# A change to a kernel

A Trainium2 kernel in raw Bass for eight cores. Each change is traced through the code before it is run; then its result is given, and at the end why.

## The inputs

The reference program's inputs, by name, type and shape, before any split over the cores:

~~~text
L0_attn_x: float32 [32, 512, 256]
L0_attn_ln_w: float32 [256]
L0_attn_ln_b: float32 [256]
L0_attn_w_xproj: float32 [256, 192]
L0_attn_w_dt: float32 [64, 256]
L0_attn_b_dt: float32 [256]
L0_attn_A_log: float32 [256, 64]
L0_attn_Dp: float32 [256]
L0_attn_w_out: float32 [256, 256]
L0_ffn_Win: float32 [256, 64]
L0_ffn_bin_: float32 [64]
L0_ffn_W1: float32 [64, 16]
L0_ffn_b1: float32 [64, 16]
L0_ffn_W2: float32 [64, 16]
L0_ffn_b2: float32 [64]
L0_ffn_Wout: float32 [64, 256]
L0_ffn_bout: float32 [256]
~~~

## The kernel

This version passes the check below. Parts that the changes do not touch are left out, as marked.

~~~python
import concourse.bass as bass
from concourse import mybir
from contextlib import ExitStack
F32 = mybir.dt.float32
BF16 = mybir.dt.bfloat16
ALU = mybir.AluOpType
ACT = mybir.ActivationFunctionType
AX = mybir.AxisListType
class Signal:
    def __init__(self, handle, per_tile, tiles):
        self.handle, self.per_tile, self.tiles = handle, per_tile, tiles
class Step:
    setup = None
    def __init__(self, r):
        self.r = r
    def of(self, signal, tile, count=None):
        per = signal.per_tile
        value = min(per * (self.r + tile) + (per if count is None else count), per * signal.tiles)
        return (signal.handle, value) if value > 0 else (self.setup.handle, 1)
def build(nc, x, per_row, x_proj, dt_proj, out_proj, bout, out, NS, M, INNER):
    TOKENS, D = x.shape
    P = 128
    H2 = D // P
    RANK = dt_proj.shape[0] - 1
    SEQ = 512
    TILES = TOKENS // P
    TC = 64
    CHUNKS = TOKENS // TC
    SEQ_TILES = SEQ // P
    G = 4
    QD = P // G
    QT = TC // G
    PARTS = 3 * H2
    TERMS = 3 * PARTS
    W = TC + 1
    UNITS = 8
    UC = P // UNITS
    NK = INNER // 2
    EPS = 1e-5
    WEIGHT_LOADS = 4
    LEAD, LAG = 3, 2
    RING = 5
    C_RING = 4
    STATS_X, NORM_X, TURN_LN, SCALE_X = 0, 3, 6, 6
    PROJECT_DT_B, PROJECT_C, SUM_DT, TAKE_T = 12, 14, 15, 15
    EXP_T, SUM_U, LN_U, RECIP_U, TURN_DX_FIRST, TURN_DX = 0, 1, 2, 3, 4, 9
    FIRST_INPUTS = (3, 3, 4, 5, 7, 9, 11, 12)
    Y_TURN, PLACE_C = 2, 3
    MIX, ADD_X = (14, 15), 14
    LAST_Y_PARTS, LAST_Y_SUM = 2, (8, 11)
    LAST_Y, LAST_MIX, LAST_TILE = 4, 6, {7: (0, 1), 8: (2, 3), 10: (4, 5)}
    NORM_X1, TURN_X1, COPY_X1, SUM_S, HIDDEN = 0, 3, 3, 4, (4, 5, 6, 7)
    SUM_G, BIAS_G, SUM_F, ADD_X1 = (8, 9), 9, 10, 10
    assert H2 * NS == P and H2 * M == P and UC * TC == 1024
    ctx = ExitStack()
    with ctx:
        def sb(name, shape, dt=F32):
            return ctx.enter_context(nc.sbuf_tensor(name, shape, dt))
        def sig(name, per_tile=1):
            return Signal(ctx.enter_context(nc.semaphore(name)), per_tile, TILES)
        delta_dram = nc.dram_tensor("delta_parts", (TILES, PARTS, P * P), BF16, kind="Internal").ap()
        dx_dram = nc.dram_tensor("dx_parts", (TILES, PARTS, P * P), BF16, kind="Internal").ap()
        b_dram = nc.dram_tensor("b_parts", (TILES, PARTS, P * P), BF16, kind="Internal").ap()
        a_dram = nc.dram_tensor("a_parts", (1, PARTS, P * P), BF16, kind="Internal").ap()
        state = sb("state", [P, 2, P, W])
        decay = sb("decay", [P, 4, UC, W])
        a_rows = sb("a_rows", [P, QD, P], BF16)
        b_rows = sb("b_rows", [P, 2, QT, P], BF16)
        delta_rows = sb("delta_rows", [P, 2, G, QD // 2, TC], BF16)
        dx_rows = sb("dx_rows", [P, 2, G, QT, P], BF16)
        c_cols = sb("c_cols", [P, 2, TC, 32])
        x_in = sb("x_in", [P, D])
        x_ln = sb("x_ln", [P, D])
        x_hat = sb("x_hat", [P, D])
        xn_t = sb("xn_t", [P, 2, H2, P])
        xd_t = sb("xd_t", [P, RING, H2, P])
        sp_t = sb("sp_t", [P, H2, P])
        sp_ln = sb("sp_ln", [P, H2, P])
        sp_e = sb("sp_e", [P, H2, P])
        sp_u = sb("sp_u", [P, H2, P])
        sp_c = sb("sp_c", [P, H2, P])
        sp_r = sb("sp_r", [P, H2, P])
        delta_parts = sb("delta_parts_sb", [P, 3, H2, P], BF16)
        dx_parts = sb("dx_parts_sb", [P, H2, 3, P], BF16)
        b_parts = sb("b_parts_sb", [P, 3, H2, P], BF16)
        c_t = sb("c_t", [P, C_RING, P])
        dtr_t = sb("dtr_t", [RANK + 1, P])
        y_tok = sb("y_tok", [P, P])
        z_t = sb("z_t", [P, H2, P])
        x_res = sb("x_res", [P, D])
        x1 = sb("x1", [P, D])
        x1_ln = sb("x1_ln", [P, D])
        x1_t = sb("x1_t", [P, H2, P])
        hidden = sb("hidden", [P, NK, P])
        g_t = sb("g_t", [P, P])
        y_out = sb("y_out", [P, D])
        stats = sb("stats", [P, 3, 6])
        moments = sb("moments", [P, 3, 2])
        rstd = sb("rstd", [P, 3, 2])
        x_rec = sb("x_rec", [P, 1])
        wdt_sb = sb("wdt_sb", [RANK + 1, D])
        bout_sb = sb("bout_sb", [1, D])
        ones_row = sb("ones_row", [1, P])
        ident = sb("ident", [P, P])
        minus_ident = sb("minus_ident", [P, P], BF16)
        w2_diag = sb("w2_diag", [P, NK, M])
        g_bias = sb("g_bias", [P, 1])
        hidden_bias = sb("hidden_bias", [P, NK])
        def parts_of(packed, shapes):
            views, at = [], 0
            for a, b in shapes:
                views.append(packed[:, at:at + a * b].rearrange("p (a b) -> p a b", a=a))
                at += a * b
            assert at == packed.shape[1]
            return views
# ... lines 116 to 121 left out
        wout_sb, win_sb, fout_sb = parts_of(out_proj_sb, ((H2, D), (H2, P), (1, D)))
        minus_half = sb("minus_half", [P, 2])
        def ps(name, shape):
            return ctx.enter_context(nc.psum_tensor(name, shape, F32))
        exponent_ps = ps("exponent_ps", [P, 1024])
        input_ps = ps("input_ps", [P, 1024])
        y_ps = ps("y_ps", [P, 512])
        tr_ps = ps("tr_ps", [P, 512])
        proj_ps = ps("proj_ps", [P, 512])
        post_ps = ps("post_ps", [P, 512])
        (per_row_loaded, weights_loaded, ident_zeroed, ident_made, rows_zeroed, a_rows_zeroed, c_zeroed,
         setup_dve, setup_act, setup_done, a_split, a_written, a_loaded, ffn_setup, ffn_biased, diag_made,
         ffn_ready) = (
            sig(name, 0) for name in (
                "per_row_loaded", "weights_loaded", "ident_zeroed", "ident_made", "rows_zeroed", "a_rows_zeroed",
                "c_zeroed", "setup_dve", "setup_act", "setup_done", "a_split", "a_written", "a_loaded", "ffn_setup",
                "ffn_biased", "diag_made", "ffn_ready"))
        exponent_filled = sig("exponent_filled", 16)
        decay_made = sig("decay_made", 16)
        input_filled = sig("input_filled", 16)
        input_placed = sig("input_placed", 16)
        scanned = sig("scanned", 16)
        carried = sig("carried", 4)
        c_placed = sig("c_placed", 4)
        y_summed = sig("y_summed", 2)
        y_copied = sig("y_copied", 2)
        y_turned = sig("y_turned", 2)
        z_made = sig("z_made", 2)
        b_written = sig("b_written", 64)
        delta_written = sig("delta_written", 32)
# ... lines 152 to 159 left out
        xn_made = sig("xn_made", 4)
# ... lines 161 to 176 left out
        mixed = sig("mixed")
# ... lines 178 to 189 left out
        def is_tile(j):
            return 0 <= j < TILES
        def is_chunk(c):
            return 0 <= c < CHUNKS
        def slot_before(st, k, s):
            if s > 0:
                return st, k, s - 1
            return (st, 0, UNITS - 1) if k else (Step(st.r - 1), 1, UNITS - 1)
        def first_chunk(st, k):
            return 2 * st.r + k + 1 == 0
        def first_input_ps(s):
            return exponent_ps if s % 2 == 0 else input_ps
        def last_chunk(st, k):
            return 2 * st.r + k == CHUNKS - 1
        def exponent_of(st, k, s):
            return input_ps if last_chunk(st, k) and s % 2 else exponent_ps
        def first_units(st, slot):
            return [u for u in range(UNITS) if st.r == -1 and FIRST_INPUTS[u] == slot]
        def y_slot(st, k, after):
            return UNITS * k + after if st.r < TILES or k == 0 else LAST_Y + after // 2
        def mix_slot(st, h):
            return MIX[h] if st.r < TILES else LAST_MIX
        def add_x_slot(st):
            return ADD_X if st.r < TILES else LAST_MIX
        def post_of(st, tile):
            return post_ps if st.r + tile < TILES - 1 else input_ps[:, 512:]
        def x1_of(st, tile):
            return x1 if st.r + tile < TILES - 1 else x_in
        def run_finish(finish, st, slot):
            if st.r > TILES and slot in sum(LAST_TILE.values(), ()):
                return
            finish(st, slot)
            for s in LAST_TILE.get(slot, ()) if st.r == TILES else ():
                finish(Step(TILES + 1), s)
        def run_steps(step):
            for i in range(-LEAD, TILES + LAG):
                step(Step(i))
        def every_part_thrice(dram):
            return dram.unsqueeze(1).broadcast_to([PARTS, 3, dram.shape[1]])
        def all_parts_thrice(dram):
            return dram.unsqueeze(0).broadcast_to([3, PARTS, dram.shape[1]])
        def token_group(dram, g):
            return dram[:, g * 2 * QT * P:(g + 1) * 2 * QT * P].rearrange("r (q c) -> q r c", c=P)
        OLD = LEAD - 1
        def softplus_rest_of_u(eng, st):
            eng.wait_ge(*st.of(u_made, OLD))
            eng.scalar_tensor_tensor(sp_c[:, :, :], sp_u[:, :, :], 1.0, sp_e[:, :, :], ALU.subtract, ALU.subtract)\
               .then_inc(softplus_steps.handle, 1)
# ... lines 238 to 248 left out
        def split(eng, st, rest, parts, signal):
            eng.tensor_copy(parts[0], rest).then_inc(signal.handle, 1)
            eng.wait_ge(*st.of(signal, OLD, 1))
            eng.tensor_tensor(rest, rest, parts[0], ALU.subtract).then_inc(signal.handle, 1)
            eng.wait_ge(*st.of(signal, OLD, 2))
            eng.tensor_copy(parts[1], rest).then_inc(signal.handle, 1)
            eng.wait_ge(*st.of(signal, OLD, 3))
            eng.tensor_tensor(parts[2], rest, parts[1], ALU.subtract).then_inc(signal.handle, 1)
        def split_delta(eng, st):
            eng.wait_ge(*st.of(softplus_steps, OLD))
            eng.wait_ge(*st.of(delta_written, OLD - 1))
            split(eng, st, sp_t[:, :, :], [delta_parts[:, a, :, :] for a in range(3)], delta_split)
        def dx_slot(st):
            return TURN_DX_FIRST if st.r + OLD == 0 else TURN_DX
        def dx_in_psum(h=None):
            if h is None:
                return proj_ps[:, 0:D].rearrange("p (h g q) -> p h q g", h=H2, g=G)
            return proj_ps[:, h * P:(h + 1) * P]
        def b_in_psum():
            return proj_ps[:, P:P + NS]
# ... lines 269 to 271 left out
        def _(sp):
            sp.dma_start(x_in[:, :], x[0:P, :]).then_inc(x_loaded.handle, 16)
            sp.dma_start(per_row_sb[:, :], per_row).then_inc(per_row_loaded.handle, 16)
            loads = [sp.dma_start(dst, src).then_inc(weights_loaded.handle, 16) for dst, src in (
                (x_proj_sb[:, :], x_proj), (wdt_sb[:, :], dt_proj), (out_proj_sb[:, :], out_proj),
                (bout_sb[:, :], bout))]
# ... lines 278 to 289 left out
            def load_delta(st, k, half):
                if not is_chunk(2 * st.r + k):
                    return
                sp.wait_ge(*st.of(exponent_filled, 0, 8 * (k - 1) + 4 * (half + 1)))
                for g in range(G):
                    lo = k * P * TC + (g * QD + half * (QD // 2)) * TC
                    sp.dma_start(delta_rows[32 * g:32 * g + TERMS, half, g, :, :].rearrange("p q t -> p (q t)"),
                                 every_part_thrice(delta_dram[st.r, :, lo:lo + QD // 2 * TC])
                                 ).then_inc(delta_loaded[half].handle, 16)
# ... lines 299 to 318 left out
            def write_b(st):
                sp.wait_ge(*st.of(b_split, 2))
                for g in range(G):
                    sp.dma_start(token_group(b_dram[st.r + 2], g),
                                 b_parts[g:P:G, :, :, :].rearrange("p a h c -> p (a h) c")
                                 ).then_inc(b_written.handle, 16)
            def write_delta(st):
                sp.wait_ge(*st.of(delta_split, 2))
                for k in range(2):
                    sp.dma_start(
                        delta_dram[st.r + 2, :, k * P * TC:(k + 1) * P * TC].rearrange("r (p t) -> p r t", t=TC),
                        delta_parts[:, :, :, k * TC:(k + 1) * TC].rearrange("p a h t -> p (a h) t")
                    ).then_inc(delta_written.handle, 16)
            def write_dx(st):
                sp.wait_ge(*st.of(dx_split, 2))
                for g in range(G):
                    sp.dma_start(token_group(dx_dram[st.r + 2], g),
                                 dx_parts[g:P:G, :, :, :].rearrange("p h a c -> p (h a) c")
                                 ).then_inc(dx_written.handle, 16)
            def load_x(tile):
                sp.dma_start(x_in[:, :], x[tile * P:(tile + 1) * P, :]).then_inc(x_loaded.handle, 16)
            def step(st):
                r = st.r
                first = r == -1
                load_delta(st, 1, 0)
                if first:
                    sp.wait_ge(rows_zeroed.handle, 1)
                else:
                    load_b(st, 0)
                load_dx(st, 0)
                if first:
                    sp.wait_ge(*st.of(delta_written, 1))
                    for half in range(2):
                        load_delta(Step(0), 0, half)
                load_delta(st, 1, 1)
                if is_tile(r + LEAD + 1):
                    sp.wait_ge(*st.of(normed, LEAD, 1))
                    load_x(r + LEAD + 1)
                if r == -LEAD:
                    load_a()
                    write_b(Step(-2))
                if is_tile(r - 1):
                    sp.wait_ge(*st.of(x1_steps, -2, 1))
                    sp.dma_start(x_res[:, :], x[(r - 1) * P:r * P, :]).then_inc(res_loaded.handle, 16)
                load_b(st, 1)
                load_dx(st, 1)
                if is_tile(r - 2):
                    sp.wait_ge(*st.of(out_made, -2))
                    sp.dma_start(out[(r - 2) * P:(r - 1) * P, :], y_out[:, :]).then_inc(out_stored.handle, 16)
                if not first:
                    sp.wait_ge(*st.of(delta_written, 1))
                    load_delta(Step(r + 1), 0, 0)
                if r == -2:
                    load_b(Step(-1), 0)
                    write_dx(st)
                    write_delta(st)
                elif is_tile(r + 2):
                    write_dx(st)
                    write_delta(st)
                if r > -LEAD and is_tile(r + LEAD):
                    write_b(Step(r + 1))
                if not first:
                    load_delta(Step(r + 1), 0, 1)
            run_steps(step)
# ... lines 383 to 385 left out
        def _(pe):
            mm = pe.matmul
            pe.wait_ge(setup_done.handle, 1)
            pe.wait_ge(weights_loaded.handle, 16 * WEIGHT_LOADS)
            def exponent(st, k, s):
                pe.wait_ge(*st.of(decay_made, 0, 8 * k + s - (1 if last_chunk(st, k) and s > 0 else 0)))
                if last_chunk(st, k) and s == 1:
                    pe.wait_ge(*st.of(input_placed, 0))
                if st.r == 0 and k == 0 and s == 0:
                    pe.wait_ge(*st.of(input_placed, 0, 8))
                if s % 4 == 0:
                    pe.wait_ge(*st.of(delta_loaded[s // 4], 0, 64 * (k + 1)))
                for q in range(4 * s, 4 * s + 4):
                    last = mm(exponent_of(st, k, s)[:, (q % 4) * G * TC:(q % 4 + 1) * G * TC], a_rows[:, q, :],
                              delta_rows[:, s // 4, :, q % (QD // 2), :], start=True, stop=True)
                last.then_inc(exponent_filled.handle, 1)
            def scan_input(st, k, s):
                kn = (k + 1) % 2
                filled = first_input_ps(s) if first_chunk(st, k) else input_ps
                pe.wait_ge(*st.of(input_placed, 0, 8 * (k + 1) + s - (1 if first_chunk(st, k) else 0)))
                if s == 0:
                    pe.wait_ge(*st.of(rows_loaded[kn], k))
                for n in range(2):
                    q = 2 * s + n
                    last = mm(filled[:, n * 512:(n + 1) * 512], b_rows[:, kn, q, :],
                              dx_rows[:, kn, :, q, :], start=True, stop=True)
                last.then_inc(input_filled.handle, 1)
            def last_y_sum(st, part):
                units, channels = UNITS // LAST_Y_PARTS, P // LAST_Y_PARTS
                ch = slice(part * channels, (part + 1) * channels)
                pe.wait_ge(*st.of(c_placed, 0))
                pe.wait_ge(*st.of(decay_made, 0))
                pe.wait_ge(*st.of(scanned, 0, UNITS + (part + 1) * units))
                for q in range(QT):
                    for g in range(G):
                        t = QT * g + q
                        last = mm(input_ps[32 * g:32 * g + 32, ch], c_cols[:, 1, t, :], state[:, 1, ch, 1 + G * q + g],
                                  start=(q == 0), stop=(q == QT - 1))
                if part == LAST_Y_PARTS - 1:
                    last.then_inc(y_summed.handle, 1)
            def turn_y(st, k):
                pe.wait_ge(*st.of(y_copied, 0, k - 1))
                if k == 0:
                    pe.wait_ge(*st.of(t_taken, LEAD - 1))
                else:
                    pe.wait_ge(*st.of(xn_made, LEAD))
                pe.transpose(tr_ps[:, 0:P], y_tok[:, :], ident[:, :]).then_inc(y_turned.handle, 1)
            def y_sum(st, k, s):
                kp = (k + 1) % 2
                if s == 0:
                    pe.wait_ge(*st.of(c_placed, 0, 2 * k))
                    pe.wait_ge(*st.of(y_copied, 0, k - 1))
                    pe.wait_ge(*st.of(scanned, 0, 8 * k))
                for n in range(2):
                    for g in range(G):
                        t = QT * g + 2 * s + n
                        last = mm(y_ps[32 * g:32 * g + 32, 0:P], c_cols[:, kp, t, :], state[:, kp, :, 1 + G * (2 * s + n) + g],
                                  start=(s == 0 and n == 0), stop=(s == UNITS - 1 and n == 1))
                if s == UNITS - 1:
                    last.then_inc(y_summed.handle, 1)
            def step(st):
                r = st.r
                if r == 0:
                    pe.wait_ge(a_loaded.handle, 16 * G)
                if r == LAG:
                    pe.wait_ge(ffn_ready.handle, 1)
                for k in range(2):
                    for s in range(UNITS):
                        if is_chunk(2 * r + k):
                            exponent(st, k, s)
                        before, kb, sb = slot_before(st, k, s)
                        if is_chunk(2 * before.r + kb - 1) and before.r < TILES:
                            y_sum(before, kb, sb)
                        for part in range(LAST_Y_PARTS):
                            if UNITS * (2 * r + k) + s == LAST_Y_SUM[part] + UNITS * (CHUNKS - 1):
                                last_y_sum(Step(TILES - 1), part)
                        if is_chunk(2 * before.r + kb + 1) and not first_chunk(before, kb):
                            scan_input(before, kb, sb)
                        for c in range(2):
                            if UNITS * k + s == y_slot(st, c, Y_TURN) and is_chunk(2 * r + c - 2):
                                turn_y(st, c)
                        for unit in first_units(st, UNITS * k + s):
                            scan_input(st, 1, unit)
                        prepare(st, UNITS * k + s)
                        run_finish(finish, st, UNITS * k + s)
            def prepare(st, slot):
                r = st.r
                if slot == TURN_LN and is_tile(r + LEAD):
                    pe.wait_ge(*st.of(normed, LEAD))
                    pe.wait_ge(*st.of(z_made, 0, -1))
                    pe.wait_ge(*st.of(t_taken, LEAD - 1))
                    for h in range(H2):
                        pe.transpose(tr_ps[:, h * P:(h + 1) * P], x_ln[:, h * P:(h + 1) * P], ident[:, :])
                    for h in range(H2):
                        last = pe.transpose(tr_ps[:, (2 + h) * P:(3 + h) * P], x_hat[:, h * P:(h + 1) * P],
                                            ident[:, :])
                    last.then_inc(x_turned.handle, 1)
                if slot == PROJECT_DT_B and is_tile(r + LEAD):
                    pe.wait_ge(*st.of(xn_made, LEAD))
                    pe.wait_ge(*st.of(dx_split, LEAD - 1))
                    for h in range(H2):
                        last = mm(proj_ps[0:RANK, 0:P], wx_sb[:, h, 0:RANK], xn_t[:, (r + LEAD) % 2, h, :],
                                  start=(h == 0), stop=(h == H2 - 1))
                    for h in range(H2):
                        last = mm(proj_ps[:, P:P + NS], xn_t[:, (r + LEAD) % 2, h, :], wx_sb[:, h, RANK:RANK + NS],
                                  start=(h == 0), stop=(h == H2 - 1))
                    last.then_inc(projected.handle, 1)
                for a in range(2):
                    if slot == PROJECT_DT_B + 1 + a and is_tile(r + LEAD):
                        pe.wait_ge(*st.of(b_split, LEAD, a + 1))
                        mm(b_in_psum(), minus_ident[:, :], b_parts[:, a, 0, 0:NS], start=False, stop=True,
                           skip_group_check=True)\
                            .then_inc(b_rest.handle, 1)
                if slot == PROJECT_C and is_tile(r + LEAD):
                    for h in range(H2):
                        last = mm(proj_ps[:, 2 * P:3 * P], wc_sb[:, h, :], xn_t[:, (r + LEAD) % 2, h, :],
                                  start=(h == 0), stop=(h == H2 - 1))
                    last.then_inc(projected.handle, 1)
                if slot == SUM_DT and is_tile(r + LEAD):
                    pe.wait_ge(*st.of(proj_copied, LEAD, 1))
                    pe.wait_ge(*st.of(z_made, 0, 0))
                    for h in range(H2):
                        last = mm(tr_ps[:, h * P:(h + 1) * P], wdt_sb[:, h * P:(h + 1) * P], dtr_t[:, :],
                                  start=True, stop=True)
                    last.then_inc(dt_summed.handle, 1)
                for a in range(2):
                    if is_tile(r + OLD) and slot == dx_slot(st) + 1 + a:
                        pe.wait_ge(*st.of(dx_split, OLD, a + 1))
                        for h in range(H2):
                            last = mm(dx_in_psum(h), minus_ident[:, :],
                                      dx_parts[:, h, a, :].rearrange("p (q g) -> p g q", g=G), start=False,
                                      stop=True, skip_group_check=True)
                        last.then_inc(dx_rest.handle, 1)
                if is_tile(r + OLD) and slot == dx_slot(st):
                    pe.wait_ge(*st.of(softplus_steps, LEAD - 1))
                    pe.wait_ge(*st.of(proj_copied, LEAD - 1))
                    for h in range(H2):
                        last = mm(dx_in_psum(h), sp_e[:, h, :], ident[:, :], start=(h == 0), stop=True, is_transpose=True,
                                  skip_group_check=True)
                    last.then_inc(dx_turned.handle, 1)
            def finish(st, slot):
                r = st.r
                for h in range(H2):
                    if slot == mix_slot(st, h) and is_tile(r - 1):
                        pe.wait_ge(*st.of(z_made, -1))
                        if r < TILES:
                            pe.wait_ge(*st.of(out_made, -2))
# ... lines 533 to 551 left out
                if slot in SUM_G:
# ... lines 553 to 555 left out
                    for n in range(at, at + part):
                        half = n % 2
                        last = mm(post[half * M:(half + 1) * M, 2 * P:3 * P], w2_diag[:, n, :], hidden[:, n, :],
                                  start=(n < 2), stop=(n >= NK - 2))
                    if slot == SUM_G[-1]:
                        last.then_inc(g_summed.handle, 1)
                if slot == SUM_F:
                    pe.wait_ge(*st.of(g_made, -2))
                    mm(post[:, 0:D], g_t[:, :], fout_sb[:, 0, :], start=True, stop=False)
                    mm(post[:, 0:D], ones_row[:, :], bout_sb[:, :], start=False, stop=True)\
                        .then_inc(f_summed.handle, 1)
            run_steps(step)
        @block.scalar
        def _(act):
# ... lines 570 to 573 left out
            def place_input(st, k, s, filled):
                act.wait_ge(*st.of(input_filled, 0, 8 * (k + 1) + s + 1))
                if s == UNITS - 1:
                    act.wait_ge(*st.of(carried, 0, 2 * k + 2))
                act.activation(state[:, (k + 1) % 2, :, 1 + 2 * G * s:1 + 2 * G * (s + 1)],
                               filled[:, :].rearrange("p (t d) -> p d t", t=2 * G),
                               ACT.Copy).then_inc(input_placed.handle, 1)
            def step(st):
                r = st.r
                for k in range(2):
                    for s in range(UNITS):
                        if is_chunk(2 * r + k):
                            act.wait_ge(*st.of(exponent_filled, 0, 8 * k + s + 1))
                            act.wait_ge(*st.of(scanned, 0, 8 * k + s + 1 - 4))
                            act.activation(decay[:, s % 4, :, 1:W],
                                           exponent_of(st, k, s)[:, :].rearrange("p (d t) -> p d t", t=TC),
                                           ACT.Exp).then_inc(decay_made.handle, 1)
                        before, kb, sb = slot_before(st, k, s)
                        if is_chunk(2 * before.r + kb + 1) and not first_chunk(before, kb):
                            place_input(before, kb, sb, input_ps)
                        slot = UNITS * k + s
                        for unit in first_units(st, slot):
                            place_input(st, 1, unit, first_input_ps(unit))
                        if slot == TAKE_T and is_tile(r + LEAD):
                            act.wait_ge(*st.of(dt_summed, LEAD))
                            act.wait_ge(*st.of(delta_split, LEAD - 1))
                            for to, f in ((sp_ln, ACT.Abs), (sp_t, ACT.Relu)):
                                act.activation(to[:, :, :], tr_ps[:, 0:D].rearrange("p (h t) -> p h t", h=H2), f)\
                                   .then_inc(t_taken.handle, 1)
                        if slot == EXP_T and is_tile(r + LEAD - 1):
                            act.wait_ge(*st.of(t_taken, LEAD - 1))
                            act.wait_ge(*st.of(dx_turned, LEAD - 2))
                            act.activation(sp_e[:, :, :], sp_ln[:, :, :], ACT.Exp, scale=-1.0)\
                               .then_inc(e_made.handle, 1)
                        if slot == SUM_U and is_tile(r + LEAD - 1):
                            act.wait_ge(*st.of(e_made, LEAD - 1))
                            act.activation(sp_u[:, :, :], sp_e[:, :, :], ACT.Identity, bias=1.0).then_inc(u_made.handle, 1)
                        if slot == LN_U and is_tile(r + LEAD - 1):
                            act.wait_ge(*st.of(u_made, LEAD - 1))
                            act.activation(sp_ln[:, :, :], sp_u[:, :, :], ACT.Ln).then_inc(ln_made.handle, 1)
                        if slot == RECIP_U and is_tile(r + LEAD - 1):
                            act.wait_ge(*st.of(ln_made, LEAD - 1))
                            act.activation(sp_r[:, :, :], sp_ln[:, :, :], ACT.Exp, scale=-1.0)\
                               .then_inc(r_made.handle, 1)
                        split_parts(st, slot)
                        run_finish(feed_forward, st, slot)
            def split_parts(st, slot):
                for a in range(3):
                    if is_tile(st.r + OLD) and slot == dx_slot(st) + a:
                        if a == 0:
                            act.wait_ge(*st.of(dx_turned, OLD))
                            act.wait_ge(*st.of(dx_written, OLD - 1))
                        else:
                            act.wait_ge(*st.of(dx_rest, OLD, a))
                        act.activation(dx_parts[:, :, a, :].rearrange("p h (q g) -> p h q g", g=G), dx_in_psum(),
                                       ACT.Copy).then_inc(dx_split.handle, 1)
                    if is_tile(st.r + LEAD) and slot == PROJECT_DT_B + a:
                        if a == 0:
                            act.wait_ge(*st.of(projected, LEAD, 1))
                            act.activation(dtr_t[0:RANK, :], proj_ps[0:RANK, 0:P], ACT.Copy)\
                               .then_inc(proj_copied.handle, 1)
                            act.wait_ge(*st.of(b_written, LEAD - 1))
                            act.wait_ge(a_written.handle, 16 * H2)
                        else:
                            act.wait_ge(*st.of(b_rest, LEAD, a))
                        if a == 2:
                            act.wait_ge(*st.of(projected, LEAD))
                        blocks = b_parts[:, a, :, :].rearrange("p h (b c) -> p (h b) c", c=NS)
                        act.activation(blocks[:, 0:2 * H2:3, :], b_in_psum().unsqueeze(1).broadcast_to([P, H2, NS]),
                                       ACT.Copy).then_inc(b_split.handle, 1)
                if is_tile(st.r + LEAD) and slot == PROJECT_C:
                    act.wait_ge(*st.of(c_placed, LEAD - C_RING))
                    act.activation(c_t[:, (st.r + LEAD) % C_RING, :], proj_ps[:, 2 * P:3 * P], ACT.Copy)\
                       .then_inc(proj_copied.handle, 1)
            def feed_forward(st, slot):
# ... lines 649 to 651 left out
                if slot == COPY_X1:
                    act.wait_ge(*st.of(x1_turned, -2))
                    act.activation(x1_t[:, :, :], post[:, 0:D].rearrange("p (h t) -> p h t", h=H2), ACT.Copy)\
                       .then_inc(x1_copied.handle, 1)
                if slot == BIAS_G:
# ... lines 657 to 662 left out
                at = HIDDEN.index(slot) * part
                act.wait_ge(ffn_biased.handle, 1)
                act.wait_ge(*st.of(s_summed, -2))
                act.wait_ge(*st.of(g_summed, -3))
# ... lines 667 to 671 left out
        def _(dve):
            def made(signal):
                count = [0]
                def then(op):
                    count[0] += 1
                    op.then_inc(signal.handle, 1)
                    dve.wait_ge(signal.handle, count[0])
                return then
# ... lines 680 to 687 left out
            dve.wait_ge(ident_made.handle, 1)
            dve.tensor_scalar(minus_ident[:, :], ident[:, :], -1.0, None, ALU.mult).then_inc(setup_done.handle, 1)
            def split_a():
                dve.wait_ge(setup_act.handle, 1)
# ... lines 692 to 698 left out
                            then(dve.tensor_tensor(sp_e[:, h, 0:NS], sp_e[:, h, 0:NS], part, ALU.subtract))
                dve.engine_nop().then_inc(a_split.handle, 1)
            def ffn_constants():
                then = made(ffn_setup)
                then(dve.tensor_scalar(hidden_bias[:, :], by_pair[:, 0, :], b2_bin[:, 0, 1:2], None, ALU.mult))
                then(dve.tensor_tensor(hidden_bias[:, :], hidden_bias[:, :], by_pair[:, 1, :], ALU.add))
                then(dve.tensor_copy(g_bias[0:M, :], b2_bin[0:M, 0, 0:1]))
                dve.engine_nop().then_inc(ffn_biased.handle, 1)
            def step(st):
                r = st.r
                for k in range(2):
                    for s in range(UNITS):
                        for c in range(2):
                            if UNITS * k + s == y_slot(st, c, 0) and is_chunk(2 * r + c - 2):
                                copy_y(st, c)
                        if is_chunk(2 * r + k):
                            dve.wait_ge(*st.of(decay_made, 0, 8 * k + s + 1))
                            if s == 0:
                                dve.wait_ge(*st.of(input_placed, 0, 8 * k + 8))
                            if s % 4 == 0:
                                dve.wait_ge(*st.of(carried, 0, 2 * k + 1 + s // 4))
                            stretch = state[:, k, UC * s:UC * (s + 1), :].rearrange("p d t -> p (d t)")
                            dve.tensor_tensor_scan(stretch, decay[:, s % 4, :, :].rearrange("p d t -> p (d t)"),
                                                   stretch, 0.0, ALU.mult, ALU.add).then_inc(scanned.handle, 1)
                        for c in range(2):
                            if UNITS * k + s == y_slot(st, c, Y_TURN + 1) and is_chunk(2 * r + c - 2):
                                make_z(st, c)
                        if s == PLACE_C:
                            place_c(st, k)
                        prepare(st, UNITS * k + s)
                        run_finish(finish, st, UNITS * k + s)
                if r == -1:
                    ffn_constants()
                    dve.wait_ge(c_zeroed.handle, 1)
            def copy_y(st, k):
                dve.wait_ge(*st.of(y_summed, 0, k - 1))
                dve.wait_ge(*st.of(y_turned, 0, k - 2))
                sums = y_ps if 2 * st.r + k - 2 < CHUNKS - 1 else input_ps
                dve.tensor_copy(y_tok[:, :].rearrange("p (g q) -> p g q", g=G),
                                sums[:, 0:P].rearrange("p (q g) -> p g q", g=G)).then_inc(y_copied.handle, 1)
            def make_z(st, k):
                dve.wait_ge(*st.of(y_turned, 0, k - 1))
                dve.wait_ge(*st.of(mixed, -2))
                tokens = slice(k * TC, (k + 1) * TC)
                dve.tensor_tensor(z_t[:, :, tokens].rearrange("p h (q g) -> p h q g", g=G),
                                  tr_ps[:, 0:P].rearrange("p (g q h) -> p h q g", g=G, h=H2),
                                  xd_t[:, (st.r - 1) % RING, :, tokens].rearrange("p h (q g) -> p h q g", g=G),
                                  ALU.add).then_inc(z_made.handle, 1)
            def place_c(st, k):
                if not is_chunk(2 * st.r + k):
                    return
                dve.wait_ge(*st.of(y_summed, 0, k - 1))
                dve.wait_ge(*st.of(proj_copied, 0))
                for h in range(H2):
                    rows = slice(h * NS, (h + 1) * NS)
                    dst = c_cols[rows, k, :, :].rearrange("p (g q) c -> p g (q c)", g=G)
                    dve.tensor_copy(dst[:, :, h:h + 34 * (QT - 1) + 1:34],
                                    c_t[rows, st.r % C_RING, k * TC:(k + 1) * TC]
                                    .rearrange("p (q g) -> p g q", g=G)).then_inc(c_placed.handle, 1)
            def prepare(st, slot):
                r = st.r
                if r == -LEAD and slot == NORM_X + 1:
                    split_a()
                if is_tile(r + OLD) and slot == SUM_U + 1:
                    softplus_rest_of_u(dve, st)
                if is_tile(r + OLD) and slot == (RECIP_U if r < 0 else RECIP_U + 1):
                    softplus_sum(dve, st)
                if r + OLD == 0 and slot == TURN_DX_FIRST + 1:
                    split_delta(dve, st)
                if not is_tile(r + LEAD):
                    return
                if slot == STATS_X:
                    dve.wait_ge(*st.of(x_loaded, LEAD))
                    dve.bn_stats(stats[:, 0, :], x_in[:, :]).then_inc(stats_made.handle, 1)
                    dve.wait_ge(*st.of(stats_made, LEAD, 1))
                    dve.bn_aggr(moments[:, 0, :], stats[:, 0, :]).then_inc(stats_made.handle, 1)
                    dve.wait_ge(*st.of(stats_made, LEAD, 2))
                    dve.tensor_scalar(rstd[:, 0, 0:1], moments[:, 0, 1:2], EPS, None, ALU.add)\
                       .then_inc(stats_made.handle, 1)
                    dve.wait_ge(*st.of(stats_made, LEAD, 3))
                    dve.reciprocal(x_rec[:, :], rstd[:, 0, 0:1]).then_inc(stats_made.handle, 1)
                    dve.wait_ge(*st.of(stats_made, LEAD, 4))
                    dve.tensor_scalar(rstd[:, 0, 1:2], x_rec[:, :], moments[:, 0, 1:2], EPS, ALU.mult, ALU.add)\
                       .then_inc(stats_made.handle, 1)
                if slot == NORM_X:
                    dve.wait_ge(*st.of(rstd_made, LEAD))
                    dve.wait_ge(*st.of(x_turned, LEAD - 1))
                    dve.tensor_scalar(x_ln[:, :], x_in[:, :], moments[:, 0, 0:1], rstd[:, 1, 0:1],
                                      ALU.subtract, ALU.mult).then_inc(normed.handle, 1)
                    dve.wait_ge(*st.of(normed, LEAD, 1))
                    dve.tensor_scalar(x_hat[:, :], x_ln[:, :], rstd[:, 1, 1:2], None, ALU.mult)\
                       .then_inc(normed.handle, 1)
                if slot == SCALE_X:
                    dve.wait_ge(*st.of(x_turned, LEAD))
                    dve.wait_ge(*st.of(softplus_steps, LEAD - 2))
                    for h in range(H2):
                        dve.tensor_scalar(xd_t[:, (r + LEAD) % RING, h, :], tr_ps[:, h * P:(h + 1) * P],
                                          by_half[:, 2, h:h + 1], None, ALU.mult).then_inc(xn_made.handle, 1)
                    for h in range(H2):
                        dve.tensor_scalar(xn_t[:, (r + LEAD) % 2, h, :], tr_ps[:, (2 + h) * P:(3 + h) * P],
                                          by_half[:, 0, h:h + 1], by_half[:, 1, h:h + 1],
                                          ALU.mult, ALU.add).then_inc(xn_made.handle, 1)
# ... lines 801 to 828 left out
        def _(pool):
            pool.memset(ident[:, :], 0.0).then_inc(ident_zeroed.handle, 1)
            pool.wait_ge(ident_zeroed.handle, 1)
            pool.affine_select(out=ident[:, :], in_=ident[:, :], compare_op=ALU.not_equal, fill=1.0, base=0,
                               pattern=[[-1, P]], channel_multiplier=1).then_inc(ident_made.handle, 1)
            for half in range(2):
                pool.memset(state[:, 0, 64 * half:64 * (half + 1), 0], 0.0).then_inc(carried.handle, 1)
            pool.memset(decay[:, :, :, 0], 0.0)
            pool.memset(b_rows[:, :, :, :].rearrange("p k q c -> p (k q c)").bitcast(F32), 0.0)
            pool.wait_ge(setup_done.handle, 1)
            def carry(st, k, half):
                c = 2 * st.r + k
                if not (is_chunk(c) and is_chunk(c + 1)):
                    return
                ch = slice(64 * half, 64 * (half + 1))
                pool.wait_ge(*st.of(scanned, 0, 8 * k + 4 * (half + 1)))
                dst = state[:, (k + 1) % 2, ch, 0]
                if k == 1 and st.r % SEQ_TILES == SEQ_TILES - 1:
                    pool.memset(dst, 0.0).then_inc(carried.handle, 1)
                else:
                    pool.tensor_copy(dst, state[:, k, ch, W - 1]).then_inc(carried.handle, 1)
            def w2_diagonals():
                last = w2_diag[:, NK - 1, :]
                pool.tensor_tensor(last, ident[:, 0:M], ident[:, M:2 * M], ALU.add).then_inc(diag_made.handle, 1)
                pool.wait_ge(diag_made.handle, 1)
                for n in range(NK):
                    op = pool.tensor_scalar(w2_diag[:, n, :], last, by_pair[:, 2, n:n + 1], None, ALU.mult)
                op.then_inc(ffn_ready.handle, 1)
            def zero_rows():
                for z in (delta_rows[:, :, :, :, :].rearrange("p k g q t -> p (k g q t)").bitcast(F32),
                          dx_rows[:, :, :, :, :].rearrange("p k g q c -> p (k g q c)").bitcast(F32)):
                    last = pool.memset(z, 0.0)
                last.then_inc(rows_zeroed.handle, 1)
            def step(st):
                r = st.r
                new = is_tile(r + LEAD)
                old = is_tile(r + LEAD - 1) and r + LEAD - 1 > 0
                if is_tile(r - 2):
                    pool.wait_ge(*st.of(x1_steps, -2))
                    pool.tensor_tensor(rstd[:, 2, 1:2], rstd[:, 2, 0:1], minus_half[:, 0:1], ALU.pow)\
                        .then_inc(x1_rstd.handle, 1)
                if new:
                    pool.wait_ge(*st.of(stats_made, LEAD))
                    pool.tensor_tensor(rstd[:, 1, :], rstd[:, 0, :], minus_half[:, :], ALU.pow)\
                        .then_inc(rstd_made.handle, 1)
                if r == -LEAD:
                    zero_rows()
                if r == -LEAD + 1:
                    pool.memset(c_cols[:, :, :, :], 0.0).then_inc(c_zeroed.handle, 1)
                    w2_diagonals()
                carry(st, 0, 0)
                if old:
                    split_delta(pool, st)
                carry(st, 0, 1)
                carry(st, 1, 0)
                carry(st, 1, 1)
            run_steps(step)
def kernel(L0_attn_x, L0_attn_ln_w, L0_attn_ln_b, L0_attn_w_xproj, L0_attn_w_dt, L0_attn_b_dt, L0_attn_A_log,
           L0_attn_Dp, L0_attn_w_out, L0_ffn_Win, L0_ffn_bin_, L0_ffn_W1, L0_ffn_b1, L0_ffn_W2, L0_ffn_b2,
           L0_ffn_Wout, L0_ffn_bout):
    import numpy as np
    import concourse.bacc as bacc
    from concourse.bass_utils import run_bass_kernel_spmd
    def halves(v):
        return np.asarray(v).reshape(2, 128).T
    def inner_pairs(v):
        m, inner = v.shape
        return np.asarray(v).reshape(m, inner // 2, 2).transpose(2, 0, 1)
# ... lines 897 to 900 left out
    def by_rows(w):
        w = np.asarray(w)
        return w.reshape(2, 128, -1).transpose(1, 0, 2).reshape(128, -1)
    def twice(w):
        return np.concatenate([w, w])
    def doubled(w):
        w = np.asarray(w).reshape(2, 128, 1, -1).transpose(1, 0, 2, 3)
        return np.concatenate([w, w], axis=2).reshape(128, -1)
# ... lines 909 to 927 left out
    args = [nc.dram_tensor(name, v.shape, mybir.dt.from_np(v.dtype), kind="ExternalInput").ap()
            for name, v in inputs[0].items()]
    args.append(nc.dram_tensor("out", x_cores[0].shape, F32, kind="ExternalOutput").ap())
# ... lines 931 to 934 left out
~~~

## The check

Each version is built for the chip and then run in the instruction-level simulator with its race detector on. The run must end, and the outputs must be finite and agree with the reference within bounds. A version can fail by a data race, a semaphore race, a deadlock, NaN or inf, wrong values, a read of memory that it has not written, or a refusal by the build. The simulator fills memory that was never written with NaN and refuses most reads of bytes that still belong to an earlier tile.

## Change 1, to the kernel above

~~~diff
--- before.py
+++ after.py
@@ -33,6 +33,8 @@
     PARTS = 3 * H2
     TERMS = 3 * PARTS
     W = TC + 1
+    QUAD = 4
+    QUADS = TC // (G * QUAD)
     UNITS = 8
     UC = P // UNITS
     NK = INNER // 2
@@ -68,7 +70,8 @@
         b_rows = sb("b_rows", [P, 2, QT, P], BF16)
         delta_rows = sb("delta_rows", [P, 2, G, QD // 2, TC], BF16)
         dx_rows = sb("dx_rows", [P, 2, G, QT, P], BF16)
-        c_cols = sb("c_cols", [P, 2, TC, 32])
+        c_cols = sb("c_cols", [P, 2, G, QUADS, 32])
+        turn_y_by = sb("turn_y_by", [P, QUAD, H2, TC // QUAD])
         x_in = sb("x_in", [P, D])
         x_ln = sb("x_ln", [P, D])
         x_hat = sb("x_hat", [P, D])
@@ -85,7 +88,7 @@
         b_parts = sb("b_parts_sb", [P, 3, H2, P], BF16)
         c_t = sb("c_t", [P, C_RING, P])
         dtr_t = sb("dtr_t", [RANK + 1, P])
-        y_tok = sb("y_tok", [P, P])
+        y_tok = sb("y_tok", [P, QUAD * P])
         z_t = sb("z_t", [P, H2, P])
         x_res = sb("x_res", [P, D])
         x1 = sb("x1", [P, D])
@@ -131,11 +134,11 @@
         post_ps = ps("post_ps", [P, 512])
         (per_row_loaded, weights_loaded, ident_zeroed, ident_made, rows_zeroed, a_rows_zeroed, c_zeroed,
          setup_dve, setup_act, setup_done, a_split, a_written, a_loaded, ffn_setup, ffn_biased, diag_made,
-         ffn_ready) = (
+         ffn_ready, y_turn_ready) = (
             sig(name, 0) for name in (
                 "per_row_loaded", "weights_loaded", "ident_zeroed", "ident_made", "rows_zeroed", "a_rows_zeroed",
                 "c_zeroed", "setup_dve", "setup_act", "setup_done", "a_split", "a_written", "a_loaded", "ffn_setup",
-                "ffn_biased", "diag_made", "ffn_ready"))
+                "ffn_biased", "diag_made", "ffn_ready", "y_turn_ready"))
         exponent_filled = sig("exponent_filled", 16)
         decay_made = sig("decay_made", 16)
         input_filled = sig("input_filled", 16)
@@ -410,17 +413,20 @@
                     last = mm(filled[:, n * 512:(n + 1) * 512], b_rows[:, kn, q, :],
                               dx_rows[:, kn, :, q, :], start=True, stop=True)
                 last.then_inc(input_filled.handle, 1)
+            def quad_of(k, q, g):
+                first = 1 + QUAD * (G * q + g)
+                return state[:, k, :, first:first + QUAD].rearrange("p d m -> p m d")
             def last_y_sum(st, part):
                 units, channels = UNITS // LAST_Y_PARTS, P // LAST_Y_PARTS
                 ch = slice(part * channels, (part + 1) * channels)
                 pe.wait_ge(*st.of(c_placed, 0))
                 pe.wait_ge(*st.of(decay_made, 0))
                 pe.wait_ge(*st.of(scanned, 0, UNITS + (part + 1) * units))
-                for q in range(QT):
+                for q in range(QUADS):
                     for g in range(G):
-                        t = QT * g + q
-                        last = mm(input_ps[32 * g:32 * g + 32, ch], c_cols[:, 1, t, :], state[:, 1, ch, 1 + G * q + g],
-                                  start=(q == 0), stop=(q == QT - 1))
+                        sums = input_ps[32 * g:32 * g + 32, 0:QUAD * P].rearrange("p (m d) -> p m d", m=QUAD)
+                        last = mm(sums[:, :, ch], c_cols[:, 1, g, q, :], quad_of(1, q, g)[:, :, ch],
+                                  start=(q == 0), stop=(q == QUADS - 1))
                 if part == LAST_Y_PARTS - 1:
                     last.then_inc(y_summed.handle, 1)
             def turn_y(st, k):
@@ -429,24 +435,31 @@
                     pe.wait_ge(*st.of(t_taken, LEAD - 1))
                 else:
                     pe.wait_ge(*st.of(xn_made, LEAD))
-                pe.transpose(tr_ps[:, 0:P], y_tok[:, :], ident[:, :]).then_inc(y_turned.handle, 1)
+                for m in range(QUAD):
+                    turned = tr_ps[:, 0:P].rearrange("p (h q m) -> p m h q", h=H2, m=QUAD)
+                    last = mm(turned[:, m, :, :], y_tok[:, m * P:(m + 1) * P], turn_y_by[:, m, :, :],
+                              start=True, stop=True)
+                last.then_inc(y_turned.handle, 1)
             def y_sum(st, k, s):
                 kp = (k + 1) % 2
+                if s % 2:
+                    return
                 if s == 0:
                     pe.wait_ge(*st.of(c_placed, 0, 2 * k))
                     pe.wait_ge(*st.of(y_copied, 0, k - 1))
                     pe.wait_ge(*st.of(scanned, 0, 8 * k))
-                for n in range(2):
-                    for g in range(G):
-                        t = QT * g + 2 * s + n
-                        last = mm(y_ps[32 * g:32 * g + 32, 0:P], c_cols[:, kp, t, :], state[:, kp, :, 1 + G * (2 * s + n) + g],
-                                  start=(s == 0 and n == 0), stop=(s == UNITS - 1 and n == 1))
-                if s == UNITS - 1:
+                q = s // 2
+                for g in range(G):
+                    last = mm(y_ps[32 * g:32 * g + 32, :], c_cols[:, kp, g, q, :], quad_of(kp, q, g),
+                              start=(q == 0), stop=(q == QUADS - 1))
+                if q == QUADS - 1:
                     last.then_inc(y_summed.handle, 1)
             def step(st):
                 r = st.r
                 if r == 0:
                     pe.wait_ge(a_loaded.handle, 16 * G)
+                if r == LAG - 1:
+                    pe.wait_ge(y_turn_ready.handle, 1)
                 if r == LAG:
                     pe.wait_ge(ffn_ready.handle, 1)
                 for k in range(2):
@@ -615,8 +628,16 @@
                             act.wait_ge(*st.of(ln_made, LEAD - 1))
                             act.activation(sp_r[:, :, :], sp_ln[:, :, :], ACT.Exp, scale=-1.0)\
                                .then_inc(r_made.handle, 1)
+                        for c in range(2):
+                            if slot == y_slot(st, c, 0) and is_chunk(2 * st.r + c - 2):
+                                copy_y(st, c)
                         split_parts(st, slot)
                         run_finish(feed_forward, st, slot)
+            def copy_y(st, k):
+                act.wait_ge(*st.of(y_summed, 0, k - 1))
+                act.wait_ge(*st.of(y_turned, 0, k - 2))
+                sums = y_ps if 2 * st.r + k - 2 < CHUNKS - 1 else input_ps
+                act.activation(y_tok[:, :], sums[:, 0:QUAD * P], ACT.Copy).then_inc(y_copied.handle, 1)
             def split_parts(st, slot):
                 for a in range(3):
                     if is_tile(st.r + OLD) and slot == dx_slot(st) + a:
@@ -708,9 +729,6 @@
                 r = st.r
                 for k in range(2):
                     for s in range(UNITS):
-                        for c in range(2):
-                            if UNITS * k + s == y_slot(st, c, 0) and is_chunk(2 * r + c - 2):
-                                copy_y(st, c)
                         if is_chunk(2 * r + k):
                             dve.wait_ge(*st.of(decay_made, 0, 8 * k + s + 1))
                             if s == 0:
@@ -730,19 +748,12 @@
                 if r == -1:
                     ffn_constants()
                     dve.wait_ge(c_zeroed.handle, 1)
-            def copy_y(st, k):
-                dve.wait_ge(*st.of(y_summed, 0, k - 1))
-                dve.wait_ge(*st.of(y_turned, 0, k - 2))
-                sums = y_ps if 2 * st.r + k - 2 < CHUNKS - 1 else input_ps
-                dve.tensor_copy(y_tok[:, :].rearrange("p (g q) -> p g q", g=G),
-                                sums[:, 0:P].rearrange("p (q g) -> p g q", g=G)).then_inc(y_copied.handle, 1)
             def make_z(st, k):
                 dve.wait_ge(*st.of(y_turned, 0, k - 1))
                 dve.wait_ge(*st.of(mixed, -2))
                 tokens = slice(k * TC, (k + 1) * TC)
-                dve.tensor_tensor(z_t[:, :, tokens].rearrange("p h (q g) -> p h q g", g=G),
-                                  tr_ps[:, 0:P].rearrange("p (g q h) -> p h q g", g=G, h=H2),
-                                  xd_t[:, (st.r - 1) % RING, :, tokens].rearrange("p h (q g) -> p h q g", g=G),
+                dve.tensor_tensor(z_t[:, :, tokens], tr_ps[:, 0:P].rearrange("p (h t) -> p h t", h=H2),
+                                  xd_t[:, (st.r - 1) % RING, :, tokens],
                                   ALU.add).then_inc(z_made.handle, 1)
             def place_c(st, k):
                 if not is_chunk(2 * st.r + k):
@@ -751,10 +762,13 @@
                 dve.wait_ge(*st.of(proj_copied, 0))
                 for h in range(H2):
                     rows = slice(h * NS, (h + 1) * NS)
-                    dst = c_cols[rows, k, :, :].rearrange("p (g q) c -> p g (q c)", g=G)
-                    dve.tensor_copy(dst[:, :, h:h + 34 * (QT - 1) + 1:34],
-                                    c_t[rows, st.r % C_RING, k * TC:(k + 1) * TC]
-                                    .rearrange("p (q g) -> p g q", g=G)).then_inc(c_placed.handle, 1)
+                    columns = c_cols[rows, k, :, :, :].rearrange("p g q c -> p (g q c)")
+                    for q in range(QUADS):
+                        first = (32 + 2 * QUAD) * q + h
+                        dst = columns.rearrange("p (g c) -> p g c", g=G)[:, :, first:first + 2 * QUAD - 1:2]
+                        op = dve.tensor_copy(dst, c_t[rows, st.r % C_RING, k * TC + G * QUAD * q:k * TC + G * QUAD * (q + 1)]
+                                             .rearrange("p (g m) -> p g m", g=G))
+                    op.then_inc(c_placed.handle, 1)
             def prepare(st, slot):
                 r = st.r
                 if r == -LEAD and slot == NORM_X + 1:
@@ -851,6 +865,11 @@
                 last = w2_diag[:, NK - 1, :]
                 pool.tensor_tensor(last, ident[:, 0:M], ident[:, M:2 * M], ALU.add).then_inc(diag_made.handle, 1)
                 pool.wait_ge(diag_made.handle, 1)
+                for m in range(QUAD):
+                    rows_of = ident[:, :].rearrange("p (g q m h) -> p m h q g", g=G, q=QUADS, m=QUAD)
+                    op = pool.tensor_copy(turn_y_by[:, m, :, :].rearrange("p h (q g) -> p h q g", g=G),
+                                          rows_of[:, m, :, :, :])
+                op.then_inc(y_turn_ready.handle, 1)
                 for n in range(NK):
                     op = pool.tensor_scalar(w2_diag[:, n, :], last, by_pair[:, 2, n:n + 1], None, ALU.mult)
                 op.then_inc(ffn_ready.handle, 1)
@@ -874,7 +893,7 @@
                 if r == -LEAD:
                     zero_rows()
                 if r == -LEAD + 1:
-                    pool.memset(c_cols[:, :, :, :], 0.0).then_inc(c_zeroed.handle, 1)
+                    pool.memset(c_cols[:, :, :, :, :], 0.0).then_inc(c_zeroed.handle, 1)
                     w2_diagonals()
                 carry(st, 0, 0)
                 if old:
~~~

### Trace

**Step 1. Hunks in order.**
1. `QUAD = 4`, `QUADS = TC // (G * QUAD)` = 64 // 16 = 4.
2. `c_cols` shrinks to [P, 2, 4, 4, 32]; `turn_y_by` [P, 4, 2, 16] is new.
3. `y_tok` grows to [P, 512].
4. A new semaphore, `y_turn_ready`.
5. `quad_of`; `last_y_sum` writes `input_ps` columns 0:512 instead of 0:128.
6. `turn_y` becomes four matmuls into `tr_ps[:, 0:P]`; `y_sum` runs on even s with 512 columns of `y_ps`; PE waits `y_turn_ready` at r == 2.
7. ACT gains `copy_y` late in the slot.
8. DVE loses `copy_y`, which stood at the start of the slot.
9. `make_z` reads `tr_ps` as (h t).
10. `place_c` makes four copies per h.
11. Pool fills `turn_y_by`; the `c_cols` memset is reshaped.

**Step 2. Are the indices right?** `place_c`: first = 40q + h, step 2, four elements. Within block q that is column 8q + 2m + h, holding token 16q + 4g + m. For q=3, h=1: first 121, end 128, inside the 128 columns of g. `quad_of(k, q, g)` starts at 1 + 4(4q+g), the same four tokens. The sum lands on row 32g + 8q + 2m + h, with the wanted value in column block m. `turn_y_by[:, m, h, 4q+g]` is identity column 32g+8q+2m+h, and `turned` puts it at h·64 + (4q+g)·4 + m, which is h·64 + token. `make_z` reads "(h t)" against tokens in natural order. The arithmetic agrees.

**Step 3. Operands.** `y_ps[32g:32g+32, :]` is 512 fp32, one bank. The four g lie in four quadrants, so their `start` flags do not meet. In `last_y_sum`, part 1's start clears the bits of the whole bank in its quadrant, but part 0 has finished and its data stays (the Trainium skill's PSUM page: bits, not data, are cleared). The `turn_y` starts likewise leave earlier columns intact. ACT reads PSUM and writes SBUF, which is legal. Pool's copy touches SBUF only, with three free dimensions. SBUF falls overall, since `c_cols` loses 12 KiB per partition.

**Step 4. Does the input overwrite state before the wider read?** `y_sum` at s=0 reads tokens 0..15; at s=6, tokens 48..63. `place_input` for s writes tokens 8s..8s+7 after `scan_input` for s, which PE issues after `y_sum` for s. For odd s the read came one slot earlier. The y_sum start still waits `scanned` of 16r+8k. Closed.

**Step 5. Is `turn_y_by` ready at first use?** `turn_y` first runs at r=1 (chunk 2·1+0−2 = 0), but the wait is `if r == LAG - 1`, r=2. Another path exists: Pool fills it at r=−2 and issues `rstd_made` at r=−1 afterwards. DVE's `NORM_X` waits on that, and PE's `TURN_LN` waits `normed` in step −1. Each Pool core serves its instructions in turn, so the later completion covers the earlier copies. Closed by that chain.

**Step 6. Deadlock from ACT's copy?** For (r, k=0), ACT slot 0 waits `y_summed` 2r−1, now raised by PE at sb=6, in slot 15 of step r−1. `y_turned` 2r−2 comes from PE slot 10 of step r−1. PE next needs `y_copied` at slots 1 and 2, and ACT's copy needs nothing from those. For k=1, ACT slot 8 needs PE slot 7 and `y_turned` from slot 2. In the last step, ACT slot 4 needs PE slot 3. No cycle.

**Step 7. Which ordering left with DVE's `copy_y`?** `turn_y` overwrites `tr_ps[:, 0:P]`, which DVE's previous `make_z` reads. `turn_y` waits only `y_copied` and `t_taken` or `xn_made`. Before the change `y_copied` came from DVE, and `copy_y` followed the preceding `make_z` on DVE's FIFO, so it carried that read's completion. Now it comes from ACT, whose copy waits `y_summed` and `y_turned`, both from PE. Is there another route from `make_z` to the next `turn_y`?

Steady step, r+LEAD < TILES: `TURN_LN` on PE waits `z_made` 2r−1 at slot 6, before `turn_y(r, 1)` at slot 10; `SUM_DT` waits 2r. Closed there.

r from TILES−3 to TILES−1: neither runs. `turn_y(r, 1)` at slot 10 follows `y_sum` at PE slot 9, which waits `scanned` 16r+8; the scans of slots 4 to 7 follow `make_z(r, 0)` of DVE slot 3. Closed. `turn_y(r+1, 0)` in the next step follows a wait on `scanned` 16(r+1), or the mix at slot 14, whose `pe.wait_ge(*st.of(z_made, -1))` asks 2r. This also closes `turn_y(TILES, 0)`.

**Step 8. The last pair, r = TILES.** `y_slot` gives turns at slots 2 and 5, makes at 3 and 5, copies at 0 and 4.
- PE slot 2: `turn_y(TILES, 0)`, `y_turned` = 2·TILES−1.
- DVE slot 3: `make_z(TILES, 0)` waits that value and reads `tr_ps[:, 0:P]`.
- PE slot 3: `last_y_sum` part 1 waits `scanned` of tile TILES−1, which precedes DVE's step TILES.
- ACT slot 4: `copy_y` waits `y_summed` 2·TILES and `y_turned` 2·TILES−1, both PE.
- PE slot 5: `turn_y(TILES, 1)` waits `y_copied` 2·TILES and `xn_made`, clamped to 4·TILES and met long ago, then writes `tr_ps[:, 0:P]`.

`TURN_LN`, `SUM_DT`, `exponent` and `y_sum` do not run here, and the mix with its `z_made` wait is at `LAST_MIX` = 6, after slot 5. Part of `finish` for slots 3 and 4 is left out; by the constants its work there is `TURN_X1` and `SUM_S`, fed by DVE's `NORM_X1` of slot 0 and ACT's `COPY_X1`. No printed line makes PE wait for `make_z(TILES, 0)`. A PE write and a DVE read of the same `tr_ps` bytes are therefore unordered.

**Step 9. Remaining places.** `place_c` signals on the last of four DVE copies; the ScalarE/VectorE queues are strict FIFO. `input_ps` bank 0 is free by `decay_made` and the input waits, and `post_of` uses the other bank. `y_tok` reuse is held by `y_turned`.

**Step 10. Forecast.** Values, shapes and progress hold. What remains is the moved copy: it took away the only order between the second-to-last `make_z` and the last `turn_y`. The missing edge exists on every schedule, although the write probably lands after the read in time. A data race on `tr_ps` at the tail is expected; the left-out `finish` lines are the only doubt.

Verdict before the run: it fails with a data race (chance of passing: 12 in 100).

### Result

The version failed with a data race.

~~~text
PsumBankConflict: PSUM bank conflict (core 0): PE WRITE(tr_ps) and the earlier DVE READ(tr_ps) both use PSUM bank 5, partitions 0-31, and nothing orders them: the earlier instruction is DVE instruction #915 and engine PE is only synchronized with DVE instructions through #914.
Prior Instruction I-9115 : DVE TensorTensor wait:S[mixed]>=15 out=[dt.float32@z_t_set:[[256, 128], [128, 2], [1, 64]]] in=[dt.float32@tr_ps_set:[[512, 128], [1, 128]], dt.float32@xd_t_set:[[1280, 128], [128, 2], [1, 64]]] op=AluOpType.add  update:S[z_made]++1
Current Instruction I-4957 :  PE Matmult wait:S[xn_made]>=64 out=[dt.float32@tr_ps_set:[[512, 128], [4, 32]]] in=[dt.float32@turn_y_by_set:[[128, 128], [1, 32]], dt.float32@y_tok_set:[[512, 128], [1, 128]]] start_tensor_calc=True stop_tensor_calc=True tile_size=(128, 128) tile_position=(0, 0) 
~~~

## Trying a fix

Steps 7 and 8 found it. `mixed>=15` is `make_z` at r = 16 = TILES, DVE #915; `xn_made>=64` is the later `turn_y(st, 1)`, I-4957. The write to `tr_ps` must wait for the preceding `z_made`, which the moved `copy_y` no longer supplies, so `turn_y` itself should wait.

~~~diff
--- before.py
+++ after.py
@@ -432,4 +432,5 @@
             def turn_y(st, k):
                 pe.wait_ge(*st.of(y_copied, 0, k - 1))
+                pe.wait_ge(*st.of(z_made, 0, k - 2))
                 if k == 0:
                     pe.wait_ge(*st.of(t_taken, LEAD - 1))
~~~

`z_made` reaches 2r+k-1 after `make_z(st, k)`, so 2r+k-2 names exactly the preceding read, for both values of k. At TILES the wait is for 31, raised at DVE slot 3, which needs only the turn of PE slot 2; PE waits at slot 5, so no cycle appears. At r=1, k=0 the count is 0 and `of` falls back to setup. The remaining risk is a left-out tail dependency or a later race that this one hid. Chance of passing: 90 in 100.

The patched version gave wrong values.

~~~text
output 0 (32, 512, 256): relative error 3.438e-01 (under 2e-2 is asked for); farthest at (30, 502, 210): -2.7588164806365967 for 3.6257388591766357
~~~

### A second try, on top of the first

The first fault is gone, and the wrong values it hid now show. `state` does not hold channels in order: `exponent` writes unit column (q % 4)·G + g from `delta_rows` group g, loaded at channel g·QD + q, so state channel 4q + g is channel 32g + q, and `dx_in_psum` permutes likewise. The old `copy_y` undid this, reading `sums` as "p (q g) -> p g q" into `y_tok` as "p (g q)". The change's ACT `copy_y` copies `sums[:, 0:QUAD * P]` straight. For example, state channel 1 is channel 32 but reaches z row 1, where `make_z` adds `xd_t` of channel 1. Step 2 checked rows and tokens, never channels. The reordering has to return inside each of the QUAD column blocks. In the copy it serves both `y_ps` and `input_ps`, and leaves `turn_y` a contiguous stationary operand.

~~~diff
--- before.py
+++ after.py
@@ -639,5 +639,7 @@
                 act.wait_ge(*st.of(y_turned, 0, k - 2))
                 sums = y_ps if 2 * st.r + k - 2 < CHUNKS - 1 else input_ps
-                act.activation(y_tok[:, :], sums[:, 0:QUAD * P], ACT.Copy).then_inc(y_copied.handle, 1)
+                act.activation(y_tok[:, :].rearrange("p (m g q) -> p m g q", m=QUAD, g=G),
+                               sums[:, 0:QUAD * P].rearrange("p (m q g) -> p m g q", m=QUAD, g=G),
+                               ACT.Copy).then_inc(y_copied.handle, 1)
             def split_parts(st, slot):
                 for a in range(3):
~~~

Each block m now sends column 4q + g to 32g + q, the inverse of the order in `state`, so z rows meet `xd_t` and the output weights in natural channel order. The row and token indices check out again, and no semaphore, byte range or count changes. Both patterns have three free dimensions, as the `dx_parts` activation already has. What remains is a further slip in values that rests on left-out lines. Chance of passing: 93 in 100.

The patched version passed the check.

The run confirms the two patches together: `z_made` for the order, the rearranged ACT `copy_y` for the values; the patched version was not run on a chip. It cures both faults and keeps the moved copy and the wide sums. Each turn now waits for the preceding `make_z`; by steps 7 and 8 only the last turn lacked that order. One forecast said that this `make_z` "needs only the turn of PE slot 2"; it also waits for `mixed`.

## Why change 1 failed

Two rules decide. First, a PE write and a DVE read in one PSUM bank and quadrant need an order between them. Before the change `y_copied` gave it: `copy_y` ran on DVE behind the previous `make_z`, and VectorE's queue is strict FIFO, by the Trainium skill's PSUM page. On ACT the copy waits only for PE's `y_summed` and `y_turned`, so at the last turn its signal says nothing of the preceding `make_z`.

Second, when a copy that also permutes moves, it must keep its permutation, or another step must take it over. The removed `copy_y` was what undid the channel order of `state`, for both `y_ps` and `input_ps`; nothing after it reorders channels before `make_z` adds `xd_t`.

On the race, the Trainium skill's PSUM page says that a TensorE write meeting a VectorE read in one bank and quadrant raises an error and spoils data. So a run on the chip would go wrong if the two overlap; no chip run shows how often (not run).

The trace in hindsight. The forecast of a data race was right. Steps 7 and 8 decided it, and step 8's pair is the one in the message.

Steps 1 and 5 are false in "r == 2" and "r=2": `LEAD, LAG = 3, 2`, so the wait stands at r = 1, before the first turn, and itself orders `turn_y_by`.

Step 2, "The arithmetic agrees", and step 10, "Values, shapes and progress hold", are false: the channel order was lost. The run with only the new wait gave wrong values, and the patched version, with the permutation back in the ACT copy, passed.

The doubt over the left-out `finish` lines is settled: they order nothing here.

To carry over. When a copy moves to another engine, list what its semaphore proved through its old queue's order and look for another wait on each item, in the last step too; then compare every rearrange in the removed copy with the new one.
